# A change to a kernel

A Trainium2 kernel in raw Bass for eight cores. Each change is traced through the code before it is run; then its result is given, and at the end why.

## The inputs

From the reference program:

~~~python
kernel_name = 'mk_sandwich_d1_jaxref_2048_10ede5'
def setup_inputs(seed: int = 0):
    np.random.seed(seed)
    _w = jnp.asarray
    def _L0_attn_setup():
        import jax, jax.numpy as jnp
        import numpy as np
        EPS = 0.0001
        NEG_BIAS = 0.01
        key = jax.random.key(seed)
        ks = jax.random.split(key, 9)
        B, L, D_MODEL, HALF = (4, 4096, 2048, 32)
        return {'u': jax.random.normal(ks[0], (B, L, D_MODEL), dtype=jnp.float32), 'Lambda_unconstrained_re': jax.random.normal(ks[1], (HALF,), dtype=jnp.float32) * 0.1 - 1.0, 'Lambda_im': jax.random.normal(ks[2], (HALF,), dtype=jnp.float32) * 3.0, 'B_re': jax.random.normal(ks[3], (HALF, D_MODEL), dtype=jnp.float32) * 0.02, 'B_im': jax.random.normal(ks[4], (HALF, D_MODEL), dtype=jnp.float32) * 0.02, 'C_re': jax.random.normal(ks[5], (D_MODEL, HALF), dtype=jnp.float32) * 0.05, 'C_im': jax.random.normal(ks[6], (D_MODEL, HALF), dtype=jnp.float32) * 0.05, 'D': jax.random.normal(ks[7], (D_MODEL,), dtype=jnp.float32) * 0.1, 'log_Delta': jax.random.uniform(ks[8], (2 * HALF,), minval=-3.0, maxval=-1.0, dtype=jnp.float32)}
    _L0_attn_in = _L0_attn_setup()
    def _L0_ffn_setup():
        import jax, jax.numpy as jnp
        import numpy as np
        DIM = 2048
        HID = 5632
        ZERO_POINT = 128.0
        def _qlinear(x, wq, scale):
            W = (wq.astype(jnp.float32) - ZERO_POINT) * scale[:, None]
            return jnp.einsum('bsd,hd->bsh', x, W)
        key = jax.random.key(seed)
        ks = jax.random.split(key, 7)
        B, S = (4, 2048)
        sg = jax.random.uniform(ks[1], (HID,)) * (0.02 / np.sqrt(DIM)) + 0.0001
        su = jax.random.uniform(ks[3], (HID,)) * (0.02 / np.sqrt(DIM)) + 0.0001
        sd = jax.random.uniform(ks[5], (DIM,)) * (0.02 / np.sqrt(HID)) + 0.0001
        return {'x': jax.random.normal(ks[0], (B, S, DIM), dtype=jnp.float32), 'wq_gate': jax.random.randint(ks[2], (HID, DIM), 0, 256, dtype=jnp.int32), 's_gate': sg, 'wq_up': jax.random.randint(ks[4], (HID, DIM), 0, 256, dtype=jnp.int32), 's_up': su, 'wq_down': jax.random.randint(ks[6], (DIM, HID), 0, 256, dtype=jnp.int32), 's_down': sd}
    _L0_ffn_in = _L0_ffn_setup()
    _d = {
        "L0_attn_u": _L0_attn_in["u"],
        "L0_attn_Lambda_unconstrained_re": _L0_attn_in["Lambda_unconstrained_re"],
        "L0_attn_Lambda_im": _L0_attn_in["Lambda_im"],
        "L0_attn_B_re": _L0_attn_in["B_re"],
        "L0_attn_B_im": _L0_attn_in["B_im"],
        "L0_attn_C_re": _L0_attn_in["C_re"],
        "L0_attn_C_im": _L0_attn_in["C_im"],
        "L0_attn_D": _L0_attn_in["D"],
        "L0_attn_log_Delta": _L0_attn_in["log_Delta"],
        "L0_ffn_wq_gate": _L0_ffn_in["wq_gate"],
        "L0_ffn_s_gate": _L0_ffn_in["s_gate"],
        "L0_ffn_wq_up": _L0_ffn_in["wq_up"],
        "L0_ffn_s_up": _L0_ffn_in["s_up"],
        "L0_ffn_wq_down": _L0_ffn_in["wq_down"],
        "L0_ffn_s_down": _L0_ffn_in["s_down"],
    }
    _x0 = _d["L0_attn_u"]
    _d["L0_attn_u"] = jax.random.normal(jax.random.fold_in(jax.random.key(seed), 1), (4, 4096, 2048), dtype=_x0.dtype)
    del _x0
    return _d
~~~

## The kernel

This version passes the check below. Parts that the changes do not touch are left out, as marked.

~~~python
import contextlib
import numpy as np
import concourse.bass as bass
import concourse.mybir as mybir
from concourse.bass_utils import run_bass_kernel_spmd
F32 = mybir.dt.float32
BF16 = mybir.dt.bfloat16
U8 = mybir.dt.uint8
I32 = mybir.dt.int32
AF = mybir.ActivationFunctionType
ALU = mybir.AluOpType
B, L, D = 4, 4096, 2048
HID = 5632
NCH = 32
T = 2048
HB = 44
PI = float(np.pi)
TWO_PI = float(2.0 * np.pi)
EPS_LN = 1e-5
KB = 1024
PASS = (256, 512, 512, 512, 256)
NP = len(PASS)
NO = tuple(n // 128 for n in PASS)
OT = tuple(sum(NO[:i]) for i in range(NP))
BLK = 256
RING = tuple(4 if n == 256 else 2 for n in PASS)
FRONT = {4: (0, 1, 2, 3, 5, 6, 9, 10), 2: (0, 1, 2, 3)}
BUS = {4: (5, 7, 10, 14), 2: (5, 7)}
BACK = {4: (11, 15, 19, 23), 2: (11, 15)}
LASTSLOT = {4: 32, 2: 24}
OFF = (0, 2, 2, 2)
WD0_ISSUE = {4: 36, 2: 28}
WD0_CONV = (41, 43)
def build_program():
    nc = bass.Bass("TRN2", target_bir_lowering=False)
    d_in = {}
    def din(name, shape, dt):
        d_in[name] = nc.dram_tensor(name, shape, dt, kind="ExternalInput").ap()
    din("u", [T, D], F32)
    din("uprev", [T, D], F32)
    din("wg", [HB, 128, D], U8)
    din("wu", [HB, 128, D], U8)
    din("wd", [4, 128, HB * 512], U8)
    din("sg", [128, HB], F32)
    din("su", [128, HB], F32)
    din("sd", [128, D], F32)
    din("drep", [128, D], F32)
    din("bx", [128, D], F32)
    din("by", [128, D], F32)
    din("ca", [128, D], F32)
    din("cb", [128, D], F32)
    din("p3", [128, 3], F32)
    out_hbm = nc.dram_tensor("out", [T, D], F32, kind="ExternalOutput").ap()
    x1_spill = nc.dram_tensor("x1sp", [T, D], F32, kind="Internal").ap()
    st = contextlib.ExitStack()
    ARENA = 207 * KB
    arena = st.enter_context(nc.sbuf_tensor("arena", [128, ARENA], U8)).ap()
    def vf32(off_kb, n):
        off = int(off_kb * KB)
        assert off % 4 == 0 and off + 4 * n <= ARENA, (off_kb, n)
        return arena[:, off:off + 4 * n].bitcast(F32)
    def vbf(off_kb, n):
        off = int(off_kb * KB)
        assert off % 2 == 0 and off + 2 * n <= ARENA, (off_kb, n)
        return arena[:, off:off + 2 * n].bitcast(BF16)
    ubuf = [vf32(8 * i, 2048) for i in range(4)]
    t1buf = [vbf(32, 2048), vbf(36, 2048)]
    xnbuf = vbf(40, 2048)
    wdp = [vbf(11 * r, 5632) for r in range(4)]
    ybuf = [vf32(44, 2048), vf32(52, 2048)]
    x1t = [vf32(44, 2048), vf32(52, 2048)]
    t1T = [vbf(60, 4096), vbf(68, 4096)]
    prod = vf32(76, 256)
    zst = vf32(77, 256)
    cz = [vbf(78, 256), vbf(78.5, 256)]
    sz = [vbf(79, 256), vbf(79.5, 256)]
    h2 = [vbf(80, 512), vbf(81, 512)]
    bt = vbf(82, 2048)
    w1 = vbf(86, 2048)
    w2 = vbf(90, 2048)
    tab4 = vf32(94, 256)
    costab = vf32(95, 256)
    sintab = vf32(96, 256)
    rtab = vf32(97, 256)
    rmat = vf32(98, 128)
    id_f = vf32(98.5, 128)
    id_bf = vbf(99, 128)
    cols = vf32(99.25, 448)
    sdrep = vf32(101, 2048)
    xnt = [vbf(109, 8192), vbf(125, 8192)]
    Hbuf = vbf(141, 22528)
    drep = vbf(201, 2048)
    st4 = vf32(205, 96)
    sgbuf = vf32(205.5, HB)
    subuf = vf32(205.75, HB)
    wgb = [vbf(185, 2048), vbf(193, 2048), vbf(165, 2048), vbf(173, 2048)]
    wub = [vbf(189, 2048), vbf(197, 2048), vbf(169, 2048), vbf(177, 2048)]
    bxs = vf32(141, 2048)
    bys = vf32(149, 2048)
    b4 = vbf(157, 2048)
    cas = vf32(165, 2048)
    cbs = vf32(173, 2048)
    ph_p = vf32(125, 256)
    ph_q = vf32(126, 256)
    ph_r = vf32(127, 256)
    ph_i = arena[:, 128 * KB:129 * KB].bitcast(I32)
    iot = vf32(129, 256)
    t64 = vf32(130, 64)
    def y4(p, ti):
        if ti < 2:
            return vf32((109 if p % 2 == 0 else 125) + 8 * ti, 2048)
        return vf32(60 + 8 * (ti - 2), 2048)
    def col(i, n=1):
        return cols[:, i:i + n]
    mv_a = [col(0, 2), col(2, 2)]
    sd_a = [col(4), col(5)]
    rs_a = [col(6), col(7)]
    nm_a = [col(8), col(9)]
    mv_y = [col(10, 2), col(12, 2)]
    sd_y = [col(14), col(15)]
    rs_y = [col(16), col(17)]
    mv_x = [col(18, 2), col(20, 2)]
    sd_x = [col(22), col(23)]
    rs_x = [col(24), col(25)]
    nm_x = [col(26), col(27)]
    shift = col(28, 16)
    mv4 = col(44, 8)
    sd4 = col(52, 4)
    rs4 = col(56, 4)
    nm4 = col(60, 4)
    bi4 = col(64, 4)
    st_a = col(68, 24)
    st_y = col(92, 24)
    st_x = col(116, 24)
    p3 = col(140, 3)
    c_lunc, c_lim, c_logd = col(140), col(141), col(142)
    c_delta, c_ab, c_e2, c_l1 = col(143), col(144), col(145), col(146)
    c_mx, c_sp, c_lamre, c_lnr = col(147), col(148), col(149), col(150)
    c_theta, c_r, c_are, c_aim = col(151), col(152), col(153), col(154)
    c_c1, c_l2, c_den, c_rden = col(155), col(156), col(157), col(158)
    c_p, c_q, c_dre, c_dim = col(159), col(160), col(161), col(162)
    c_sdim, c_nsl, c_p2, c_q2 = col(163), col(164), col(165), col(166)
    c_eps, c_sgn, c_s1, c_m1, c_m2 = (col(167), col(168), col(169), col(170),
                                      col(171))
    zinit = col(172)
    ps = [st.enter_context(nc.psum_tensor(f"ps{i}", [128, 512], F32)).ap()
          for i in range(8)]
    psb = [x.bitcast(BF16) for x in ps]
    def ffn_bank(p, m):
        return ps[(0, 1, 2)[m % 3] + (0 if p % 2 == 0 else 4)]
    def s5_base(q):
        return 4 if q % 2 == 1 or q == 0 else 0
    def tr_bank(q, h):
        return psb[s5_base(q) + h]
    def bu_bank(q):
        return ps[s5_base(q) + 2]
    def y_bank(q, qu):
        return ps[s5_base(q) + 3] if qu % 2 == 0 else ps[7 - s5_base(q)]
    def s2_bank_ap(p, dg, ti):
        first = 4 if p % 2 == 0 else 0
        return ps[(first if dg % 2 == 0 else 4 - first) + ti]
    def sem(name):
        return st.enter_context(nc.semaphore(name))
    p3_in, b_in, c_in, k_in, d_rep_in = (sem("p3_in"), sem("b_in"),
                                         sem("c_in"), sem("k_in"),
                                         sem("d_rep_in"))
    u_in = [sem(f"u_in{i}") for i in range(4)]
    x1_out = [sem(f"x1_out{i}") for i in range(4)]
    x1_in = [sem(f"x1_in{i}") for i in range(2)]
    res_out = [sem(f"res_out{i}") for i in range(2)]
    wg_in = [sem(f"wg_in{i}") for i in range(4)]
    wu_in = [sem(f"wu_in{i}") for i in range(4)]
    wd_in = [sem(f"wd_in{i}") for i in range(4)]
    konst, signs, skip_ok = sem("konst"), sem("signs"), sem("skip_ok")
    coef, coef_a, bt_mm, bt_ev = (sem("coef"), sem("coef_a"), sem("bt_mm"),
                                  sem("bt_ev"))
    tabs_ok, phase_ok, sin_ok, b4_ok, w12_ok = (
        sem("tabs_ok"), sem("phase_ok"), sem("sin_ok"), sem("b4_ok"),
        sem("w12_ok"))
    a_st, a_mv, a_sd, a_rs, a_nm, a_app = (sem("a_st"), sem("a_mv"),
                                           sem("a_sd"), sem("a_rs"),
                                           sem("a_nm"), sem("a_app"))
    tp_mm, tp_ev, bu_mm, carry_mm = (sem("tp_mm"), sem("tp_ev"),
                                     sem("bu_mm"), sem("carry_mm"))
    rot_ok, carry_ok, scan_ok, cs_ok = (sem("rot_ok"), sem("carry_ok"),
                                        sem("scan_ok"), sem("cs_ok"))
    y_mm, y_ev, y_st, y_mv, y_sd, y_rs, y_sh = (
        sem("y_mm"), sem("y_ev"), sem("y_st"), sem("y_mv"), sem("y_sd"),
        sem("y_rs"), sem("y_sh"))
    x1_ok, x_st, x_mv, x_sd, x_rs, x_nm, xn_ok = (
        sem("x1_ok"), sem("x_st"), sem("x_mv"), sem("x_sd"), sem("x_rs"),
        sem("x_nm"), sem("xn_ok"))
    g_mm, u_mm, silu_ok, h_ok = (sem("g_mm"), sem("u_mm"), sem("silu_ok"),
                                 sem("h_ok"))
    wdz, s2_piece, s2_done, e_sc, e_st = (sem("wdz"), sem("s2_piece"),
                                          sem("s2_done"), sem("e_sc"),
                                          sem("e_st"))
    l4_mv, l4_sd, l4_rs, l4_nm, l4_bi, l4_app, res_ok = (
        sem("l4_mv"), sem("l4_sd"), sem("l4_rs"), sem("l4_nm"),
        sem("l4_bi"), sem("l4_app"), sem("res_ok"))
    def fi0(q):
        return 2 * OT[q]
    def own_tile(j):
        return (j // 2) % 2 == 1
    def row_tile(j):
        return 2 * (j // 4) + j % 2
    def front_of(k):
        return 4 * (k // 2) + 2 + k % 2
    def tile_buf(j):
        return row_tile(j) if own_tile(j) else 2 + j % 2
    uuse = {}
    ucnt = [0, 0, 0, 0]
    for q in range(NP):
        for j in range(2 * NO[q]):
            ucnt[tile_buf(j)] += 1
            uuse[fi0(q) + j] = (tile_buf(j), ucnt[tile_buf(j)])
    tj = {}
    for q in range(NP):
        for s in range(LASTSLOT[NO[q]] + 1):
            for j in range(2 * NO[q]):
                if s == FRONT[NO[q]][j] + 3:
                    tj["a", fi0(q) + j] = len(tj)
            for k in range(NO[q]):
                if s == BACK[NO[q]][k] + 8:
                    tj["x", OT[q] + k] = len(tj)
    wuse = {}
    wcnt = [0, 0, 0, 0]
    for p in range(NP):
        for hb in range(HB):
            b = hb % RING[p]
            wcnt[b] += 1
            wuse[p, hb] = (b, wcnt[b])
    spill = {}
    scnt = [0, 0, 0, 0]
    for q in range(NP):
        for k in range(NO[q]):
            scnt[k] += 1
            spill[OT[q] + k] = (k, scnt[k])
    def jobs_through(q):
        return max(n for (w, i), n in tj.items()
                   if (i < 2 * OT[q] + 2 * NO[q] if w == "a"
                       else i < OT[q] + NO[q])) + 1
    def s2n(p, dg, ti):
        return 4 * OT[p] + dg * NO[p] + ti + 1
    def blk0(q):
        return OT[q]
    def emit_sync(q_):
        def u_tile(q, j):
            fi = fi0(q) + j
            src = d_in["u"] if own_tile(j) else d_in["uprev"]
            r = OT[q] + row_tile(j)
            b = tile_buf(j)
            if j in (4, 5):
                q_.wait_ge(a_app, fi - 3)
            if j in (6, 7):
                q_.wait_ge(a_app, fi - 1)
            q_.dma_start(ubuf[b][:, :],
                         src[r * 128:(r + 1) * 128, :]).then_inc(
                             u_in[b], 16)
        def x1_store(q, k):
            go = OT[q] + k
            q_.wait_ge(x1_ok, go + 1)
            q_.dma_start(x1_spill[go * 128:(go + 1) * 128, :],
                         ubuf[spill[go][0]][:, :]).then_inc(
                             x1_out[spill[go][0]], 16)
        def x1_load(p, ti):
            go = OT[p] + ti
            q_.wait_ge(x1_out[spill[go][0]], 16 * spill[go][1])
            q_.dma_start(x1t[ti % 2][:, :],
                         x1_spill[go * 128:(go + 1) * 128, :]).then_inc(
                             x1_in[ti % 2], 16)
        def store(p, ti):
            go = OT[p] + ti
            q_.wait_ge(res_ok, go + 1)
            q_.dma_start(out_hbm[go * 128:(go + 1) * 128, :],
                         x1t[ti % 2][:, :]).then_inc(res_out[ti % 2], 16)
        q_.dma_start(p3, d_in["p3"]).then_inc(p3_in, 16)
        u_tile(0, 0)
        q_.dma_start(bxs[:, :], d_in["bx"]).then_inc(b_in, 16)
        q_.dma_start(bys[:, :], d_in["by"]).then_inc(b_in, 16)
        u_tile(0, 1)
        u_tile(0, 2)
        u_tile(0, 3)
        q_.dma_start(cas[:, :], d_in["ca"]).then_inc(c_in, 16)
        q_.dma_start(cbs[:, :], d_in["cb"]).then_inc(c_in, 16)
        q_.dma_start(sgbuf[:, :], d_in["sg"]).then_inc(k_in, 16)
        q_.dma_start(subuf[:, :], d_in["su"]).then_inc(k_in, 16)
        q_.dma_start(sdrep[:, :], d_in["sd"]).then_inc(k_in, 16)
        x1_store(0, 0)
        x1_store(0, 1)
        for p in range(NP):
            if p + 1 < NP:
                if p >= 1:
                    q_.wait_ge(s2_done, s2n(p - 1, 3, NO[p - 1] - 1))
                    for j in range(4):
                        u_tile(p + 1, j)
                else:
                    q_.wait_ge(xn_ok, OT[0] + NO[0])
                    for b in range(4):
                        if scnt_at(0, b):
                            q_.wait_ge(x1_out[b], 16 * scnt_at(0, b))
                    for j in range(4):
                        u_tile(1, j)
            if p >= 1:
                for ti in range(NO[p - 1]):
                    store(p - 1, ti)
                    if ti + 2 < NO[p - 1]:
                        go = OT[p - 1] + ti
                        q_.wait_ge(res_out[ti % 2],
                                   16 * (go // 2 + 1))
                        x1_load(p - 1, ti + 2)
            if p + 1 < NP:
                for j in range(4, 2 * NO[p + 1]):
                    u_tile(p + 1, j)
                for k in range(NO[p + 1]):
                    x1_store(p + 1, k)
            if p + 1 < NP:
                q_.wait_ge(x1_ok, OT[p + 1] + NO[p + 1])
            else:
                q_.wait_ge(res_out[0], 16 * (OT[p] // 2))
                q_.wait_ge(res_out[1], 16 * (OT[p] // 2))
            x1_load(p, 0)
            x1_load(p, 1)
        store(NP - 1, 0)
        store(NP - 1, 1)
        q_.wait_ge(res_out[0], 16 * 8)
        q_.wait_ge(res_out[1], 16 * 8)
        for b in range(4):
            q_.wait_ge(x1_out[b], 16 * scnt[b])
    def scnt_at(q, b):
        return sum(1 for go, (bb, n) in spill.items()
                   if bb == b and go < OT[q] + NO[q])
    def emit_gpsimd(g):
        g.memset(id_f[:, :], 1.0).then_inc(konst, 1)
        g.memset(id_bf[:, :], 1.0).then_inc(konst, 1)
        g.wait_ge(konst, 2)
        g.affine_select(id_f[:, :], id_f[:, :], pattern=[[-1, 128]],
                        compare_op=ALU.is_equal, fill=0.0, base=0,
                        channel_multiplier=1).then_inc(konst, 1)
        g.affine_select(id_bf[:, :], id_bf[:, :], pattern=[[-1, 128]],
                        compare_op=ALU.is_equal, fill=0.0, base=0,
                        channel_multiplier=1).then_inc(konst, 1)
        g.iota(iot[:, :], pattern=[[1, BLK]], base=1, channel_multiplier=0,
               allow_small_or_imprecise_dtypes=True).then_inc(konst, 1)
        g.memset(c_eps, EPS_LN).then_inc(konst, 1)
        g.memset(rmat[:, :], 0.0).then_inc(konst, 1)
        g.memset(rtab[:, :], 1.0).then_inc(konst, 1)
        g.memset(zinit, 0.0).then_inc(konst, 1)
        g.dma_start(drep[:, :], d_in["drep"]).then_inc(d_rep_in, 16)
        def weights(p, hb):
            b, n = wuse[p, hb]
            g.dma_start(wgb[b][:, :], d_in["wg"][hb, :, :]).then_inc(
                wg_in[b], 16)
            g.dma_start(wub[b][:, :], d_in["wu"][hb, :, :]).then_inc(
                wu_in[b], 16)
        def skip_term(go):
            q = max(i for i in range(NP) if OT[i] <= go)
            k = go - OT[q]
            fi = fi0(q) + front_of(k)
            g.wait_ge(a_app, fi + 1)
            if go == 0:
                g.wait_ge(d_rep_in, 16)
            if k >= 2:
                g.wait_ge(x1_ok, go - 1)
            elif q >= 2:
                g.wait_ge(res_out[0], 16 * ((OT[q - 2] + NO[q - 2]) // 2))
                g.wait_ge(res_out[1], 16 * ((OT[q - 2] + NO[q - 2]) // 2))
            elif q == 1:
                g.wait_ge(x1_ok, OT[0] + NO[0])
            g.tensor_tensor(ybuf[k % 2][:, :], t1buf[fi % 2][:, :],
                            drep[:, :], ALU.mult).then_inc(skip_ok, 1)
        def down_piece(p, dg, r):
            g.dma_start(wdp[r][:, :],
                        d_in["wd"][dg, :, 5632 * r:5632 * (r + 1)]).then_inc(
                            wd_in[r], 16)
        g.wait_ge(u_in[1], 16)
        g.wait_ge(u_in[3], 16)
        weights(0, 0)
        weights(0, 1)
        skip_term(0)
        skip_term(1)
        g.wait_ge(w12_ok, 2)
        weights(0, 2)
        weights(0, 3)
        for p in range(NP):
            for hb in range(HB):
                if hb + RING[p] < HB:
                    g.wait_ge(u_mm, p * HB + hb + 1)
                    weights(p, hb + RING[p])
                if p + 1 < NP:
                    s = hb - OFF[p]
                    for k in range(NO[p + 1]):
                        at = (FRONT[NO[p + 1]][front_of(k)] + 3 if k < 2
                              else BACK[NO[p + 1]][k - 2] + 5)
                        if s == at:
                            skip_term(OT[p + 1] + k)
                if hb == WD0_ISSUE[NO[min(p + 1, NP - 1)]]:
                    if p + 1 < NP:
                        g.wait_ge(tp_mm, 2 * jobs_through(p + 1))
                        g.wait_ge(xn_ok, OT[p + 1] + NO[p + 1])
                        g.wait_ge(skip_ok, OT[p + 1] + NO[p + 1])
                        for b in range(4):
                            if scnt_at(p + 1, b):
                                g.wait_ge(x1_out[b], 16 * scnt_at(p + 1, b))
                    for r in range(4):
                        down_piece(p, 0, r)
            if p + 1 < NP:
                g.wait_ge(u_mm, (p + 1) * HB)
                weights(p + 1, 0)
                weights(p + 1, 1)
            for dg in range(3):
                for r in range(4):
                    if r < 3:
                        g.wait_ge(s2_piece, (p * 4 + dg) * 3 + r + 1)
                    else:
                        g.wait_ge(s2_done, s2n(p, dg, NO[p] - 1))
                    down_piece(p, dg + 1, r)
            if p + 1 < NP and RING[p + 1] == 4:
                g.wait_ge(s2_done, s2n(p, 3, NO[p] - 1))
                weights(p + 1, 2)
                weights(p + 1, 3)
    def emit_scalar(s_):
        s_.wait_ge(p3_in, 16)
        s_.activation(c_delta, c_logd, AF.Exp).then_inc(coef_a, 1)
        s_.activation(c_ab, c_lunc, AF.Abs).then_inc(coef_a, 1)
        s_.wait_ge(coef_a, 2)
        s_.activation(c_e2, c_ab, AF.Exp, scale=-1.0).then_inc(coef_a, 1)
        s_.wait_ge(coef_a, 3)
        s_.activation(c_l1, c_e2, AF.Ln, bias=1.0).then_inc(coef_a, 1)
        s_.wait_ge(coef, 4)
        s_.activation(c_r, c_lnr, AF.Exp).then_inc(coef_a, 1)
        s_.wait_ge(phase_ok, 1)
        s_.activation(sintab[:, :], ph_p[:, :], AF.Sin).then_inc(sin_ok, 1)
        s_.activation(ph_q[:, :], ph_p[:, :], AF.Abs).then_inc(sin_ok, 1)
        s_.wait_ge(phase_ok, 2)
        s_.activation(costab[:, :], ph_r[:, :], AF.Sin).then_inc(sin_ok, 1)
        def sqrt_a(fi):
            s_.wait_ge(a_mv, fi + 1)
            if fi >= 2:
                s_.wait_ge(a_rs, fi - 1)
            s_.activation(sd_a[fi % 2], mv_a[fi % 2][:, 1:2], AF.Sqrt,
                          bias=c_eps).then_inc(a_sd, 1)
        def apply_a(q, j):
            fi = fi0(q) + j
            s_.wait_ge(a_nm, fi + 1)
            if fi >= 2:
                s_.wait_ge(tp_mm, 2 * tj["a", fi - 2] + 2)
                qq, jj = (q, j - 2) if j >= 2 else (q - 1,
                                                   2 * NO[q - 1] - 2 + j)
                if own_tile(jj):
                    s_.wait_ge(skip_ok, OT[qq] + row_tile(jj) + 1)
            if j < 2 and q >= 2:
                s_.wait_ge(s2_done, s2n(q - 2, 3, NO[q - 2] - 1))
            s_.activation(t1buf[fi % 2][:, :], ubuf[tile_buf(j)][:, :],
                          AF.Identity, scale=rs_a[fi % 2],
                          bias=nm_a[fi % 2]).then_inc(a_app, 1)
        def evac_a(q, j):
            fi = fi0(q) + j
            n = tj["a", fi]
            blk = fi // 2
            if blk >= 2:
                s_.wait_ge(bu_mm, blk - 1)
            if q >= 2 and j < 4:
                s_.wait_ge(res_ok, OT[q - 2] + NO[q - 2])
            for h in range(2):
                s_.wait_ge(tp_mm, 2 * n + h + 1)
                s_.activation(
                    t1T[blk % 2].rearrange("p (k t) -> p k t", k=16)[
                        :, 8 * h:8 * h + 8, (fi % 2) * 128:
                        (fi % 2) * 128 + 128],
                    tr_bank(q, h).rearrange("p (k t) -> p k t", k=8),
                    AF.Copy).then_inc(tp_ev, 1)
        def evac_x(q, k):
            n = tj["x", OT[q] + k]
            if k == 0 and q >= 2:
                s_.wait_ge(res_ok, OT[q - 2] + NO[q - 2])
            for h in range(2):
                s_.wait_ge(tp_mm, 2 * n + h + 1)
                s_.activation(
                    xnt[q % 2][:, 0:16 * PASS[q]].rearrange(
                        "p (k t) -> p k t", k=16)[
                        :, 8 * h:8 * h + 8, k * 128:k * 128 + 128],
                    tr_bank(q, h).rearrange("p (k t) -> p k t", k=8),
                    AF.Copy).then_inc(tp_ev, 1)
        def step(q, s, late):
            no, fr, bk = NO[q], FRONT[NO[q]], BACK[NO[q]]
            if not late:
                for j in range(2 * no):
                    if s == fr[j] + 1:
                        sqrt_a(fi0(q) + j)
                for k in range(no):
                    go = OT[q] + k
                    if s == bk[k] + 3:
                        s_.wait_ge(y_mv, go + 1)
                        if go >= 2:
                            s_.wait_ge(y_rs, go - 1)
                        s_.activation(sd_y[go % 2], mv_y[go % 2][:, 1:2],
                                      AF.Sqrt, bias=c_eps).then_inc(y_sd, 1)
                    if s == bk[k] + 6:
                        s_.wait_ge(x_mv, go + 1)
                        if go >= 2:
                            s_.wait_ge(x_rs, go - 1)
                        s_.activation(sd_x[go % 2], mv_x[go % 2][:, 1:2],
                                      AF.Sqrt, bias=c_eps).then_inc(x_sd, 1)
                for j in range(2 * no):
                    if s == fr[j] + 2:
                        apply_a(q, j)
                for k in range(no):
                    go = OT[q] + k
                    if s == bk[k] + 7:
                        s_.wait_ge(x_nm, go + 1)
                        if go >= 1:
                            s_.wait_ge(tp_mm, 2 * tj["x", go - 1] + 2)
                        s_.activation(xnbuf[:, :],
                                      ubuf[spill[go][0]][:, :], AF.Identity,
                                      scale=rs_x[go % 2],
                                      bias=nm_x[go % 2]).then_inc(xn_ok, 1)
            else:
                for j in range(2 * no):
                    if s == fr[j] + 3:
                        evac_a(q, j)
                for k in range(no):
                    if s == bk[k] + 8:
                        evac_x(q, k)
        def l4_root(p):
            s_.wait_ge(l4_mv, OT[p] + NO[p])
            s_.activation(sd4[:, 0:NO[p]],
                          mv4.rearrange("p (t c) -> p t c", c=2)[
                              :, 0:NO[p], 1],
                          AF.Sqrt, bias=c_eps).then_inc(l4_sd, 1)
        def l4_apply(p, ti):
            s_.wait_ge(l4_bi, p + 1)
            s_.activation(y4(p, ti)[:, :], y4(p, ti)[:, :], AF.Identity,
                          scale=rs4[:, ti:ti + 1],
                          bias=bi4[:, ti:ti + 1]).then_inc(l4_app, 1)
        for s in range(LASTSLOT[NO[0]]):
            step(0, s, False)
            step(0, s, True)
        s_.wait_ge(k_in, 48)
        for p in range(NP):
            for hb in range(HB):
                n = p * HB + hb
                if p >= 1:
                    if hb == 0:
                        l4_root(p - 1)
                    if hb < NO[p - 1]:
                        l4_apply(p - 1, hb)
                if p + 1 < NP:
                    step(p + 1, hb - OFF[p], False)
                s_.wait_ge(g_mm, n + 1)
                if n >= 2:
                    s_.wait_ge(h_ok, n - 1)
                s_.activation(h2[hb % 2][:, 0:PASS[p]],
                              ffn_bank(p, 2 * hb)[:, 0:PASS[p]], AF.Silu,
                              scale=sgbuf[:, hb:hb + 1]).then_inc(silu_ok, 1)
                if p + 1 < NP:
                    step(p + 1, hb - OFF[p], True)
        l4_root(NP - 1)
        for ti in range(NO[NP - 1]):
            l4_apply(NP - 1, ti)
    def emit_tensor(t):
        t.wait_ge(konst, 4)
        t.wait_ge(b4_ok, 1)
        for kt in range(16):
            tr = t.transpose(psb[kt // 8][:, (kt % 8) * 128:
                                          (kt % 8 + 1) * 128],
                             b4[:, kt * 128:(kt + 1) * 128], id_bf[:, :])
            if kt % 8 == 7:
                tr.then_inc(bt_mm, 1)
        def free_s5_banks(q):
            if q >= 2:
                t.wait_ge(e_st, s2n(q - 2, 3, NO[q - 2] - 1))
        def transposes(q, n, src, ready, count):
            t.wait_ge(ready, count)
            for h in range(2):
                if n >= 1:
                    t.wait_ge(tp_ev, 2 * (n - 1) + h + 1)
                for kk in range(8):
                    kt = 8 * h + kk
                    tr = t.transpose(tr_bank(q, h)[:, kk * 128:
                                                   (kk + 1) * 128],
                                     src[:, kt * 128:(kt + 1) * 128],
                                     id_bf[:, :])
                    if kk == 7:
# ... lines 585 to 600 left out
        def carry(q, b):
            blk = blk0(q) + b
            if blk == 0:
                t.wait_ge(tabs_ok, 4)
            t.wait_ge(scan_ok, blk + 1)
            t.matmul(bu_bank(q)[:, 511:512], rmat[:, :],
                     zst[:, BLK - 1:BLK], start=True,
                     stop=True).then_inc(carry_mm, 1)
# ... lines 609 to 657 left out
        for p in range(NP):
            n_tok = PASS[p]
            t.wait_ge(tp_ev, 2 * jobs_through(p))
            for hb in range(HB):
# ... lines 662 to 718 left out
    def emit_vector(v):
# ... lines 720 to 827 left out
        def transposed_b():
            for h in range(2):
                v.wait_ge(bt_mm, h + 1)
                v.tensor_copy(bt[:, 1024 * h:1024 * (h + 1)],
                              psb[h][:, :]).then_inc(bt_ev, 1)
        def output_matrix():
            v.wait_ge(c_in, 32)
            v.tensor_scalar(w1[:, :], cas[:, :], c_s1, None,
                            ALU.mult).then_inc(w12_ok, 1)
            v.tensor_scalar(w2[:, :], cbs[:, :], -2.0, None,
                            ALU.mult).then_inc(w12_ok, 1)
# ... lines 839 to 852 left out
        def norm_a(q, j):
            fi = fi0(q) + j
            v.wait_ge(a_sd, fi + 1)
            if fi >= 2:
                v.wait_ge(a_app, fi - 1)
            v.reciprocal(rs_a[fi % 2], sd_a[fi % 2]).then_inc(a_rs, 1)
            v.wait_ge(a_rs, fi + 1)
            v.scalar_tensor_tensor(nm_a[fi % 2], mv_a[fi % 2][:, 0:1], -1.0,
                                   rs_a[fi % 2], ALU.mult,
                                   ALU.mult).then_inc(a_nm, 1)
# ... lines 863 to 888 left out
        def carry_copy(q, b):
            blk = blk0(q) + b
            v.wait_ge(carry_mm, blk + 1)
            v.tensor_copy(zinit, bu_bank(q)[:, 511:512]).then_inc(carry_ok,
                                                                  1)
        def own_before(blk):
            n = 0
            for q in range(NP):
                for b in range(NO[q]):
                    if blk0(q) + b < blk and b % 2 == 1:
                        n += 1
            return n
        def y_evac(q, k, half):
            go = OT[q] + k
            if half == 0:
                v.wait_ge(skip_ok, go + 1)
            for qu in (2 * half, 2 * half + 1):
                v.wait_ge(y_mm, 4 * go + qu + 1)
                v.tensor_tensor(ybuf[k % 2][:, 512 * qu:512 * qu + 512],
                                y_bank(q, qu),
                                ybuf[k % 2][:, 512 * qu:512 * qu + 512],
                                ALU.add).then_inc(y_ev, 1)
# ... lines 911 to 923 left out
        def norm_y(q, k):
            go = OT[q] + k
            v.wait_ge(y_sd, go + 1)
            if go >= 2:
                v.wait_ge(x1_ok, go - 1)
            v.reciprocal(rs_y[go % 2], sd_y[go % 2]).then_inc(y_rs, 1)
            v.wait_ge(y_rs, go + 1)
            v.scalar_tensor_tensor(shift[:, go:go + 1], mv_y[go % 2][:, 0:1],
                                   -1.0, rs_y[go % 2], ALU.mult,
                                   ALU.mult).then_inc(y_sh, 1)
        def residual(q, k):
            go = OT[q] + k
            ub = ubuf[spill[go][0]]
            v.wait_ge(y_rs, go + 1)
            v.wait_ge(a_app, fi0(q) + front_of(k) + 1)
            v.scalar_tensor_tensor(ub[:, :], ybuf[k % 2][:, :],
                                   rs_y[go % 2], ub[:, :], ALU.mult,
                                   ALU.add).then_inc(x1_ok, 1)
# ... lines 942 to 954 left out
        def norm_x(q, k):
            go = OT[q] + k
            v.wait_ge(x_sd, go + 1)
            if go >= 2:
                v.wait_ge(xn_ok, go - 1)
            v.reciprocal(rs_x[go % 2], sd_x[go % 2]).then_inc(x_rs, 1)
            v.wait_ge(x_rs, go + 1)
            v.scalar_tensor_tensor(nm_x[go % 2], mv_x[go % 2][:, 0:1], -1.0,
                                   rs_x[go % 2], ALU.mult,
                                   ALU.mult).then_inc(x_nm, 1)
# ... lines 965 to 994 left out
        def hidden(p, hb):
            n = p * HB + hb
            v.wait_ge(u_mm, n + 1)
            v.wait_ge(silu_ok, n + 1)
            v.scalar_tensor_tensor(
                Hbuf[:, hb * PASS[p]:(hb + 1) * PASS[p]],
                ffn_bank(p, 2 * hb + 1)[:, 0:PASS[p]], subuf[:, hb:hb + 1],
                h2[hb % 2][:, 0:PASS[p]], ALU.mult, ALU.mult).then_inc(
                    h_ok, 1)
        def zero_point(p, dg, r):
            n = p * 4 + dg
            v.wait_ge(wd_in[r], 16 * (n + 1))
            v.tensor_scalar(wdp[r][:, :], wdp[r][:, :], -128.0, None,
                            ALU.add).then_inc(wdz, 1)
# ... lines 1009 to 1021 left out
        def l4_moments(p):
            v.wait_ge(e_st, s2n(p, 3, NO[p] - 1))
            if p >= 1:
                v.wait_ge(l4_app, OT[p])
            for ti in range(NO[p]):
                v.bn_aggr(mv4[:, 2 * ti:2 * ti + 2],
                          st4[:, ti * 24:(ti + 1) * 24]).then_inc(l4_mv, 1)
        def l4_norm(p):
            n = NO[p]
            mean = mv4.rearrange("p (t c) -> p t c", c=2)[:, 0:n, 0]
            v.wait_ge(l4_sd, p + 1)
            v.reciprocal(rs4[:, 0:n], sd4[:, 0:n]).then_inc(l4_rs, 1)
            v.wait_ge(l4_rs, p + 1)
            v.scalar_tensor_tensor(nm4[:, 0:n], mean, -1.0, rs4[:, 0:n],
                                   ALU.mult, ALU.mult).then_inc(l4_nm, 1)
            v.wait_ge(l4_nm, p + 1)
            v.tensor_tensor(bi4[:, 0:n], nm4[:, 0:n],
                            shift[:, OT[p]:OT[p] + n],
                            ALU.add).then_inc(l4_bi, 1)
        def result(p, ti):
            go = OT[p] + ti
            v.wait_ge(l4_app, go + 1)
            v.wait_ge(x1_in[ti % 2], 16 * (go // 2 + 1))
            v.tensor_tensor(x1t[ti % 2][:, :], y4(p, ti)[:, :],
                            x1t[ti % 2][:, :], ALU.add).then_inc(res_ok, 1)
# ... lines 1047 to 1080 left out
        for ti in range(NO[NP - 1]):
# ... lines 1082 to 1084 left out
        def _(q):
            emit_sync(q)
        @block.gpsimd
        def _(g):
            emit_gpsimd(g)
        @block.scalar
        def _(s):
            emit_scalar(s)
        @block.vector
        def _(v):
            emit_vector(v)
        @block.tensor
        def _(t):
            emit_tensor(t)
    st.close()
    return nc
def _u8view(wq_int32):
    a = np.ascontiguousarray(np.asarray(wq_int32))
    assert a.dtype == np.int32
    return np.ascontiguousarray(a.view(np.uint8)[..., ::4])
def _stage_w_hd(wq):
    a = _u8view(wq).reshape(HB, 128, 16, 128)
    a = np.ascontiguousarray(a.transpose(0, 3, 2, 1))
    return a.reshape(HB, 128, 2048)
def _stage_w_dh(wq):
    a = np.ascontiguousarray(_u8view(wq).T)
    a = a.reshape(HB, 128, 4, 512).transpose(2, 1, 0, 3)
    return np.ascontiguousarray(a).reshape(4, 128, HB * 512)
def _chunks(a, h):
    return np.ascontiguousarray(
        a.reshape(L // (2 * BLK), 2, BLK, D)[:, h].reshape(T, D))
def kernel(L0_attn_u, L0_attn_Lambda_unconstrained_re, L0_attn_Lambda_im,
# ... lines 1117 to 1139 left out
    p3 = np.ascontiguousarray(np.tile(np.stack([
# ... lines 1141 to 1163 left out
~~~

## The check

Each version is built for the chip and then run in the instruction-level simulator with its race detector on. The run must end, and the outputs must be finite and agree with the reference within bounds. A version can fail by a data race, a semaphore race, a deadlock, NaN or inf, wrong values, a read of memory that it has not written, or a refusal by the build. The simulator fills memory that was never written with NaN and refuses most reads of bytes that still belong to an earlier tile. The race detector takes semaphore waits and drains, with what follows from them, as order. Queue order serves between TensorE's matmuls and transposes, except in the row-tile case below; on another engine it does not order a compute instruction's write after an earlier compute instruction's read, whatever the distance. It also counts as data races, when nothing orders them, two engines on one PSUM bank and 32-partition quadrant, reads included; two matmuls from different row tiles of one tiling mode into one bank and quadrant; and two Pool instructions in which different Q7 cores both read or both write the same 16 partitions, the cores being counted from each operand's start partition. A wait on an engine's compute instruction covers its earlier compute instructions. Most reads of SBUF or PSUM bytes last written under another tensor's name are refused, padding included.

## Change 1, to the kernel above

~~~diff
--- before.py
+++ after.py
@@ -18,7 +18,7 @@
 TWO_PI = float(2.0 * np.pi)
 EPS_LN = 1e-5
 KB = 1024
-PASS = (256, 512, 512, 512, 256)
+PASS = (512, 512, 512, 512)
 NP = len(PASS)
 NO = tuple(n // 128 for n in PASS)
 OT = tuple(sum(NO[:i]) for i in range(NP))
~~~

### Trace

1. The diff has one hunk, `PASS = (512, 512, 512, 512)`.
   - It gives NP=4, NO=(4,4,4,4), OT=(0,4,8,12) and RING=(2,2,2,2), with total rows still 2048.
   - It touches the first and last pass: u tiles, x1 spills, skip terms, weight slots, banks, and every loop over NP.

2. Table indices. `OFF` is read at p=0..2 and has four entries. FRONT, BACK, BUS and LASTSLOT have key 4. Hbuf needs 44*512 = 22528, its size. `xnt` holds 16*512 = 8192. `shift` and the out tensor still cover 16 tiles. No shape breaks on the printed lines.

3. Bank map at the start. s5_base(0)=4 and s5_base(1)=4, as before. Pass 0's FFN uses banks 0,1,2, and `y_bank` uses ps[7] and ps[3]. The map depends on the parity of p and q, with q=0 set apart, not on NO. The width of a pass does not move a bank here.

4. u tiles of pass 0. There are now 2*NO[0]=8 (j=0..7). `tile_buf` for j=0..7 is 2,3,0,1,2,3,2,3, so `uuse` gives j=4 use 2 of buffer 2, a count of 32. Who issues them? The prologue has `u_tile(0, 0)` to `u_tile(0, 3)` only. Inside the loop every call is `u_tile(p + 1, j)` or `u_tile(1, j)`, so pass 0's j=4..7 are never issued. Before, NO[0]=2 needed exactly four tiles.

5. What the sync queue does next. It issues `x1_store(0, 0)`, waiting for x1_ok 1, then `x1_store(0, 1)`, waiting for 2. At p=0 it waits `q_.wait_ge(xn_ok, OT[0] + NO[0])`, now 4. After that come waits on x1_out[b] for all four b, since scnt_at(0,b)=1 each, but stores for k=2,3 of pass 0 are absent too. So x1_out[2] >= 16 has no increment ahead of it.

6. Can xn_ok reach 4? Scalar's `step(0, s)` runs to LASTSLOT 32 with eight tiles. Apply for k=2 on xnbuf needs x1_ok 3, which needs `y_evac(0, 2)`, whose wait is `v.wait_ge(skip_ok, go + 1)` = 3.
   - Pool's prologue issues only `skip_term(0)` and `skip_term(1)`. Later ones are `skip_term(OT[p + 1] + k)`, beginning at go=4.
   - The first of those lies behind `g.wait_ge(u_mm, 1)` at hb=0. Tensor reaches hb only after `t.wait_ge(tp_ev, 2 * jobs_through(0))`, which needs all pass 0 jobs, evac_x of k=3 included.
   - skip_ok therefore stays at 2 and the circle is closed whatever stats_a does. Its waits on `skip_ok`, `u_mm` and `tp_ev` are on printed lines; some links between them, Vector's step among them, are in lines left out.

7. Does it stall earlier? `stats_a` is left out; `uuse` presumably feeds its u_in wait. If so, Vector stops at slot 5 (FRONT[4][4]=5), because u_in[2] stays at 16.

8. Weight slots. The prologue still has `weights(0, 2)` and `weights(0, 3)` after `g.wait_ge(w12_ok, 2)`.
   - With RING[0]=2, `wuse[0, 2]` is buffer 0, the same as weights(0,0).
   - Does anything order the two DMAs into wgb[0]? Pool waits on a_app, d_rep_in and w12_ok, none of which follows wg_in[0]. The Trainium skill states that two DMAs are ordered only by a completion semaphore, so this is a write after write without order, if reached.
   - The loop would also load hb=2 a second time, spoiling the counts of wg_in.

9. Is that reached before the stall? Pool needs a_app 4 for skip_term(1) (front_of(1)=3), then w12_ok 2. Apply of j=3 falls at slot 5, the slot of tile 4's statistics. The order of Vector's norm and stats within that slot, and the place of `output_matrix()`, are in lines left out. If either comes after the stall, Pool never issues the second load. That Pool was written to take both skip terms before the w12_ok wait hints that the latter comes late, though it proves nothing.

10. The tail. After the last pass only `store(NP - 1, 0)` and `store(NP - 1, 1)` are issued, and rows 2,3 of pass 3 are neither loaded nor stored. `q_.wait_ge(res_out[0], 16 * 8)` could reach only 7*16. That is a second certain hang, later on.

11. Weighing. The hang in pass 0 is certain on every schedule: missing loads, missing skip terms and the wait for xn_ok 4. The unordered weight DMA is a rival that would be met earlier if `output_matrix` runs ahead of slot 5. The forecast is a deadlock, with a data race as the alternative.

Verdict before the run: it deadlocks (chance of passing: 1 in 100).

### Result

The version failed with a data race.

~~~text
RaceCondition: Single-core race (core 0)
WRITE(arena) without proper synchronization with prior op WRITE(arena) that updates wg_in0 to 16, but this WRITE only waited on wg_in0 >= 0. Both are SDMA packets (numbered per (queue, engine) ring, over the whole run, in the order their producers registered them): prior is packets on SWDGE queue 0 (qPoolDynamic) engines 0,1,2,3,4,5,6,7,8,9,10,11,12,13,14,15 (#1 on engine 0); current is packets on SWDGE queue 0 (qPoolDynamic) engines 0,1,2,3,4,5,6,7,8,9,10,11,12,13,14,15 (#5 on engine 0): same ring (engine 0), but no packet from #1 up to (not including) #5 carries DMB or WB, and a bit on the l [cut]
Prior Instruction I-217 :  PL DMACopy out=[dt.bfloat16@arena_set+94720:[[105984, 128], [1, 2048]]] in=[dt.uint8@wg_set:[[2048, 128], [1, 2048]]] queue=qPoolDynamic mode=Copy oob_is_err=True cce_op=AluOpType.bypass single_packet=False ant_dge_precooked=False  update:S[wg_in0]+=16
Current Instruction I-227 :  PL DMACopy out=[dt.bfloat16@arena_set+94720:[[105984, 128], [1, 2048]]] in=[dt.uint8@wg_set+524288:[[2048, 128], [1, 2048]]] queue=qPoolDynamic mode=Copy oob_is_err=True cce_op=AluOpType.bypass single_packet=False ant_dge_precooked=False  update:S[wg_in0]+=16
~~~

## Trying a fix

Step 8 found this fault. I-217 is `weights(0, 0)` into `wgb[0]`, and I-227 is `weights(0, 2)`, ring packets #1 and #5, with `wg_in0` waited at 0. The ring sentence is cut. The repair must fit the whole prologue and tail to four tiles, since steps 4 to 6 and 10 also hold.

~~~diff
--- before.py
+++ after.py
@@ -287,6 +287,8 @@
         q_.dma_start(subuf[:, :], d_in["su"]).then_inc(k_in, 16)
         q_.dma_start(sdrep[:, :], d_in["sd"]).then_inc(k_in, 16)
-        x1_store(0, 0)
-        x1_store(0, 1)
+        for j in range(4, 2 * NO[0]):
+            u_tile(0, j)
+        for k in range(NO[0]):
+            x1_store(0, k)
         for p in range(NP):
             if p + 1 < NP:
@@ -322,6 +324,10 @@
             x1_load(p, 0)
             x1_load(p, 1)
-        store(NP - 1, 0)
-        store(NP - 1, 1)
+        for ti in range(NO[NP - 1]):
+            store(NP - 1, ti)
+            if ti + 2 < NO[NP - 1]:
+                go = OT[NP - 1] + ti
+                q_.wait_ge(res_out[ti % 2], 16 * (go // 2 + 1))
+                x1_load(NP - 1, ti + 2)
         q_.wait_ge(res_out[0], 16 * 8)
         q_.wait_ge(res_out[1], 16 * 8)
@@ -378,9 +384,10 @@
         weights(0, 0)
         weights(0, 1)
-        skip_term(0)
-        skip_term(1)
+        for k in range(NO[0]):
+            skip_term(k)
         g.wait_ge(w12_ok, 2)
-        weights(0, 2)
-        weights(0, 3)
+        if RING[0] == 4:
+            weights(0, 2)
+            weights(0, 3)
         for p in range(NP):
             for hb in range(HB):
~~~

With a ring of two, hb=2 is loaded only in the loop, behind `u_mm` 1. Pass 0 gets eight u tiles, four skip terms and four spills. The tail gives each `res_out` eight stores. No SBUF region grows past its place. The risk lies in left-out Vector and Tensor lines that may assume a narrow first or last pass; the slot tables suggest that they are general, so a pass is more likely than not. Chance of passing: 77 in 100.

The patched version passed the check.

The run confirms the three hunks together, though none was tested alone and the patched version was not run on a chip. The patch cures the fault: `wgb[0]` is filled again only behind `u_mm`. That `u_mm` follows the first load as well rests on Tensor's own wait for it, which is in lines left out; the passing run bears it out. All four 512-row passes are kept. With `RING[0]` at 2, `g.wait_ge(w12_ok, 2)` guards no prologue load any more; it is a leftover and costs no part of the change. That the left-out lines are general was a guess in the forecast.

## Why change 1 failed

The Trainium skill's DMA page gives the rule: a shared queue does not order two DMAs' writes, and the order that a kernel author has is the completion semaphore. In the passing kernel `RING[0]` was 4, so hb=2 and 3 had buffers of their own. On a chip the second load could also replace block 0's weights before any matmul reads them, though the hang of steps 4 to 6 would keep this version from reaching those matmuls.

The trace in hindsight. Step 8 had the cause exactly. Step 11 ranked it wrongly, leaning on the hint in step 9. Step 9 took the order of Pool's waits as a hint that `w12_ok` comes late, though `output_matrix` itself waits only for `c_in` 32, and both of its loads are issued in the prologue, before `x1_store(0, 0)`. Step 11 then called the hang the first failure, without evidence that Pool stalls before `g.wait_ge(w12_ok, 2)`. Between the two loads the printed Pool waits ask only for `a_app` 4, `d_rep_in` and `w12_ok`, and tiles 0 to 3 are all issued. The message proves that Pool got past.

The faults of steps 4 to 6 stand in the code: tiles 4 to 7, the stores of k=2 and 3, and skip terms 2 and 3 of pass 0 are never issued. No run showed that hang. The patched version issues all of them, and it also mends the tail named in step 10.

Step 10's count holds: seven stores on each buffer give 7·16 against the awaited 16·8.

To carry over. When a change alters a ring's depth, recompute the slot of every hard-coded prologue load, and look for a wait that comes, directly or through other waits, after the slot's earlier DMA has completed and after its readers. Rank a certain hang first only after finding where each queue stops before the race.
